# A change to a kernel

A Trainium2 kernel in raw Bass. Each change is traced through the code before it is run; then its result is given, and at the end why.

## The inputs

From the reference program:

~~~python
kernel_name = 'mk_xattn_seq_d4_seqx_r8_91b437'
~~~

The reference program's inputs, by name, type and shape:

~~~text
x: float32 [32, 64, 128]
ctx_1024: float32 [32, 64, 128]
mask_SxS2_ik0: int32 [64, 64]
mask_Bx1x1xS2_if1: int32 [32, 1, 1, 64]
mask_Bx1xSxS2_ff0: float32 [32, 1, 64, 64]
L0_xattn_Wq: float32 [128, 128]
L0_xattn_bq: float32 [128]
L0_xattn_Wk: float32 [128, 128]
L0_xattn_bk: float32 [128]
L0_xattn_Wv: float32 [128, 128]
L0_xattn_bv: float32 [128]
L0_xattn_Wo: float32 [128, 128]
L0_xattn_bo: float32 [128]
L0_xattn_ln_gamma: float32 [128]
L0_xattn_ln_beta: float32 [128]
L1_xattn_self_wq: float32 [128, 128]
L1_xattn_self_bq: float32 [128]
L1_xattn_self_wk: float32 [128, 128]
L1_xattn_self_bk: float32 [128]
L1_xattn_self_wv: float32 [128, 128]
L1_xattn_self_bv: float32 [128]
L1_xattn_self_wo: float32 [128, 128]
L1_xattn_self_bo: float32 [128]
L1_xattn_cross_wq: float32 [128, 128]
L1_xattn_cross_bq: float32 [128]
L1_xattn_cross_wk: float32 [128, 128]
L1_xattn_cross_bk: float32 [128]
L1_xattn_cross_wv: float32 [128, 128]
L1_xattn_cross_bv: float32 [128]
L1_xattn_cross_wo: float32 [128, 128]
L1_xattn_cross_bo: float32 [128]
L1_xattn_ff_w1: float32 [128, 512]
L1_xattn_ff_b1: float32 [512]
L1_xattn_ff_w2: float32 [512, 128]
L1_xattn_ff_b2: float32 [128]
L1_xattn_n1_g: float32 [128]
L1_xattn_n1_b: float32 [128]
L1_xattn_n2_g: float32 [128]
L1_xattn_n2_b: float32 [128]
L1_xattn_n3_g: float32 [128]
L1_xattn_n3_b: float32 [128]
L2_xattn_Wt: float32 [128, 128]
L2_xattn_bt: float32 [128]
L2_xattn_Wv: float32 [128, 128]
L2_xattn_bv: float32 [128]
L2_xattn_Wg: float32 [128, 256]
L2_xattn_bg: float32 [128]
L2_xattn_gamma: float32 [128]
L2_xattn_beta: float32 [128]
L3_xattn_ln1_w: float32 [128]
L3_xattn_ln2_w: float32 [128]
L3_xattn_Wq: float32 [128, 1024]
L3_xattn_Wk: float32 [128, 256]
L3_xattn_Wv: float32 [128, 256]
L3_xattn_Wo: float32 [1024, 128]
L3_xattn_Wgate: float32 [128, 512]
L3_xattn_Wup: float32 [128, 512]
L3_xattn_Wdown: float32 [512, 128]
~~~

## The kernel

This version passes the check below. Parts that the changes do not touch are left out, as marked.

~~~python
from contextlib import ExitStack
import numpy as np
import concourse.bass as bass
from concourse import mybir
F32 = mybir.dt.float32
BF16 = mybir.dt.bfloat16
I32 = mybir.dt.int32
ALU = mybir.AluOpType
ACT = mybir.ActivationFunctionType
AX = mybir.AxisListType
B, S, D = 32, 64, 128
H, DH = 16, 8
GB = 4
GT = GB * S
NG = B // GB
NT = B * S // 128
TG = GT // 128
# ... lines 18 to 20 left out
FT = FF // 128
NKV, HD3 = 4, 64
# ... lines 23 to 28 stand in the diff
    + ["bt", "bvis", "bg", "ln1", "ln2"] + [f"hm{c}" for c in range(4)])}
RV = {n: i for i, n in enumerate(["bo0", "bo1", "bo2", "b2", "g1", "be1", "g2", "be2", "g3", "be3", "g4", "be4", "bv0", "bv1", "bv2"])}
BV = RV["bv0"]
C_ID, C_E2, C_SA, C_SB, C_S2, C_ROPEQ, C_COS, C_SIN, C_END = 0, 128, 256, 384, 512, 640, 768, 832, 896
# ... lines 33 to 35 left out
VIS = 8
WARM = 9
S_BANK, PT_BANK, A_BANK, N_BANK, SUM_BANK = (0, 1, 2, 3), (4, 5), 6, 7, 5
UP_BANK, FIN_BANK, DOWN_BANK = ((1, 2), (3, 0)), 6, 5
RING3 = (7, 4, 1, 2, 3, 0, 6, 5)
KEPT = 3
def constants():
# ... lines 43 to 53 left out
    cos, sin = np.cos(ang).T.astype(np.float32), np.sin(ang).T.astype(np.float32)
    sin = np.concatenate([-sin[:HD3 // 2], sin[HD3 // 2:]], 0)
    c[:, C_ROPEQ:C_ROPEQ + 2 * S] = np.tile(np.concatenate([cos, -sin], 1), (2, 1)) * np.float32(HD3 ** -0.5)
# ... lines 57 to 59 left out
def build(nc, dr, out):
    with ExitStack() as ctx:
        def sb(name, shape, dt=F32):
            return ctx.enter_context(nc.sbuf_tensor(name, shape, dt))
        def sem(name):
            return ctx.enter_context(nc.semaphore(name))
        x_all = sb("x_all", [128, NT, D])
# ... lines 67 to 70 left out
        ctx_t = wide[:, 2048:4096]
        r_op = wide[:, 4096:6144].rearrange("p (a c k) -> p a c k", a=2, c=4)
        k_t = wide[:, 6144:6656].rearrange("p (a k) -> p a k", a=2)
        blocks = sb("blocks", [128, 3584])
        v3 = [blocks[:, n:n + 512].rearrange("p (t n) -> p t n", t=TG) for n in (0, 512, 3072)]
        v_bd = blocks[:, 0:3072].rearrange("p (a b d) -> p a b d", a=3, b=GB * NP)
        q_t = blocks[:, 3072:3584].rearrange("p (a q) -> p a q", a=2)
        late = sb("late", [128, 2 * 8 * GT])
        a3_t = late[:, :].rearrange("p (a n q) -> p a n q", a=2, n=8)
        m3 = late[:, 0:B * S].rearrange("p (b k) -> p b k", b=B)
# ... lines 81 to 87 stand in the diff
        rv = sb("rv", [128, len(RV), D])
        idb = sb("idb", [128, NSEL, 128], BF16)
# ... lines 90 to 115 left out
        a_t = sb("a_t", [128, 2, GT])
        resb = sb("resb", [128, 2, TG, D])
# ... lines 118 to 124 stand in the diff
        pt = shared[:, :].rearrange("p (a r n) -> p a r n", a=2, r=RG)
        h_t = shared[:, 0:2048].rearrange("p (a i q) -> p a i q", a=2, i=FT)
        p3 = sb("p3", [128, 3, 512])
        vpool = sb("vpool", [128, B])
# ... lines 129 to 133 left out
        agm = sb("agm", [128, 2, GB])
        agm2 = sb("agm2", [128, 2, GB])
# ... lines 136 to 143 left out
        fus = sb("fus", [128, 2, GT])
        fused = wide[:, 7168:7680].rearrange("p (a n) -> p a n", a=2)
# ... lines 146 to 152 stand in the diff
        vph = sb("vph", [128, B])
# ... lines 154 to 160 stand in the diff
        msc = sb("msc", [128, NT])
        rsc = sb("rsc", [128, NT])
# ... lines 163 to 170 left out
        h3 = wa[:, :, :, :].rearrange("p a b c -> p (a b c)")[:, 0:FT * GT].rearrange("p (n q) -> p n q", n=FT)
        th = (w1[:, :], w2[:, :, :].rearrange("p a b -> p (a b)"))
# ... lines 173 to 179 stand in the diff
        ident = cst[:, C_ID:C_ID + 128]
# ... lines 181 to 185 left out
            return cv[:, i:i + 1]
# ... lines 187 to 193 stand in the diff
            f_in f_ine f_h f_g f_o f_y f_st f_mv f_ve f_r f_yn f_x f_res
            v_sum v_mean v_pe v_evac v_half g_max g_max2 g_exp g_er g_sc g_gm g_gp g_sig g_w g_fm g_f
            g_st g_mv g_ve g_r g_yn g_yg g_x
            h_sq h_ms h_r h_n p_use d_use a_use c_sq c_ms c_r w_ln d_kc d_kr q_sin q_swap0 q_swap1 q_rot s3 s3m s3x s3e s3s s3r s3n t3 t3e pv3 pv3e
            m_sq m_ms m_r m_n m_th st_out""".split()
        sm = {n: sem(n) for n in names}
        block = ctx.enter_context(nc.Block())
# ... lines 201 to 215 stand in the diff
             ("mg1", -1), ("mu1", -1), ("t0", 0), ("t1", 0)),
        )
        ROUNDS = range(NG + 2)
        EARLY_A = {2: (("k", 0),), 3: (("v", 0), ("l_text", 0)), 4: (("l_text", 1),), 5: (("kt", 0),),
                   6: (("k", 1), ("l_back", 0)), 7: (("l_back", 1),)}
        EARLY_B = {2: (("l_in", 0),), 3: (("l_gate", 0), ("l_in", 1)), 4: (("l_gate", 1),), 6: (("v", 1),), 7: (("in", 0),)}
        EARLY = [use for g in range(NG + 1) for part in (EARLY_A, EARLY_B) for use in part.get(g, ())]
        RAMP = (("q0", 0), ("q1", 0), ("q2", 0), ("q3", 0))
        PER_UNIT = {"s0": "s3x", "s1": "s3x", "t0": "t3e", "t1": "t3e", "pv0": "pv3e", "pv1": "pv3e"}
# ... lines 225 to 231 stand in the diff
        NEARLY = len(EARLY)
        slot = {use: n for n, use in enumerate(order)}
        def filled(what, g):
            return sum(w not in PER_UNIT for w, _ in order[:slot[what, g] + 1])
# ... lines 236 to 239 left out
        def bank_of(what, i):
            return ps[:, ring_bank(slot[what, i]), :]
        def q_rows(g, i):
            m = 2 * (i % 2)
            return q3[g % 2][:, i // 2, m:m + 2, :].rearrange("p m (b q) -> p (m b) q", q=S)
# ... lines 245 to 257 left out
        def _(eng):
# ... lines 259 to 267 left out
            for r in range(RG):
                eng.dma_start(mself[32 * r:32 * r + 32, :, :], dr["mask_self"].rearrange("(s r) k -> r s k", s=2))\
                   .then_inc(sm["ld_m"], 16)
                eng.dma_start(mcross[32 * r:32 * r + 2, :, :], dr["mask_cross"].rearrange("(n b) k -> b n k", b=2))\
                   .then_inc(sm["ld_m"], 16)
            eng.dma_start(w1[:, :], dr["w1"]).then_inc(sm["ld_w"], 16)
            eng.dma_start(w2[:, :, :], dr["w2"].rearrange("(t p) n -> p t n", p=128)).then_inc(sm["ld_w"], 16)
            eng.dma_start(wl2[:, :, :].rearrange("p a b -> p (a b)"), dr["wl2"]).then_inc(sm["ld_w"], 16)
            m3_src = dr["mask_l3"].rearrange("b q k -> q b k")
            for half in range(2):
                eng.dma_start(m3[half * S:(half + 1) * S, :, :], m3_src).then_inc(sm["ld_w3"], 16)
            eng.dma_start(ctx_tok[:, :, :], dr["ctx_tok"].rearrange("(n p) d -> p n d", p=128)).then_inc(sm["ld_w3"], 16)
            for t, n in ((wq3[:, :, :].rearrange("p a b -> p (a b)"), "wq3"),
# ... lines 281 to 284 left out
                eng.dma_start(t, dr[n]).then_inc(sm["ld_w3"], 16)
# ... lines 286 to 299 stand in the diff
                if g + 2 < NG:
                    swap_halves(g + 2)
                eng.wait_ge(*released("md", g))
                eng.dma_start(o_v[:, TG * g:TG * g + TG, :], x_all[:, TG * g:TG * g + TG, :])\
                   .then_inc(sm["st_out"], 16)
            eng.wait_ge(sm["st_out"], 16 * NG)
# ... lines 306 to 309 left out
        def _(pe):
            mm = nc.tensor.matmul
            pe.wait_ge(sm["ones_set"], 1)
            pe.wait_ge(sm["q_abs"], 1)
            mm(QSUM[:, 0:4], ones[:, :], qs[:, :], start=True, stop=True).then_inc(sm["q_sum"], 1)
            for i in range(WARM):
                mm(ps[:, S_BANK[i % 4], 0:128], ones[:, :], ones[:, :], start=True, stop=True)
            pe.wait_ge(sm["ld_small"], 32)
# ... lines 318 to 356 left out
            def scores(w):
# ... lines 358 to 372 left out
                elif ph == 2:
                    for r in range(RG):
                        two = slice(32 * r, 32 * r + 2)
# ... lines 376 to 391 left out
            def transpose_probs(w, r):
# ... lines 393 to 396 left out
                bank = pt_bank(n)
# ... lines 398 to 449 left out
            def mlp_up(g):
                pe.wait_ge(sm["f_ine"], g + 1)
                if g == 0:
                    pe.wait_ge(sm["act_exp"], RG * NW)
                if g >= 2:
                    pe.wait_ge(sm["f_g"], 2 * g - 2)
                for i in range(FT):
                    bank = UP_BANK[g % 2][i // 2]
                    ins = mm(ps[:, bank, (i % 2) * GT:(i % 2) * GT + GT], w1[:, i * 128:i * 128 + 128], in_t[:, g % 2, :],
                             start=True, stop=True, skip_group_check=True)
                    if i % 2:
                        ins.then_inc(sm["f_h"], 1)
            def mlp_down(g):
                pe.wait_ge(sm["f_g"], 2 * g + 2)
                if g == 0:
                    pe.wait_ge(sm["act_pt"], RG * NW)
                if g >= 1:
                    pe.wait_ge(sm["f_y"], g)
                for t in range(TG):
                    for i in range(FT):
                        ins = mm(ps[:, DOWN_BANK, t * 128:t * 128 + 128], h_t[:, g % 2, i, t * 128:t * 128 + 128],
                                 w2[:, i, :], start=(i == 0), stop=(i == FT - 1), skip_group_check=True)
                ins.then_inc(sm["f_o"], 1)
# ... lines 473 to 511 left out
            def part_in(what, g):
# ... lines 513 to 527 left out
                bank = bank_of(what, g)
# ... lines 529 to 555 left out
            def part_gate(g):
                pe.wait_ge(*released("l_text", g))
                bank = bank_of("l_gate", g)
# ... lines 559 to 578 left out
            def take_bank(what, i):
                n = slot[what, i]
                bank = ring_bank(n)
# ... lines 582 to 641 left out
            def transpose3(t):
                take_bank(f"t{t % 2}", t // 2)
                pe.wait_ge(sm["s3n"], t + 1)
                bank = bank_of(f"t{t % 2}", t // 2)
# ... lines 646 to 663 left out
            def use_bank(what, i):
                if what == "s0":
                    scores3(i)
                elif what == "pv0":
                    values3(i)
                elif what in ("t0", "t1"):
# ... lines 670 to 678 stand in the diff
                    mlp_in(g + 1)
                mlp_down(g - 1)
                for use in EARLY_B.get(g, ()):
# ... lines 682 to 687 stand in the diff
                    for use in half(r, h):
                        use_bank(*use)
        @block.scalar
        def _(act):
            A_ = nc.scalar.activation
            act.dma_start(cst[:, 0:128], dr["cst"][:, 0:128]).then_inc(sm["ld_small"], 16)
            act.dma_start(cv[:, :], dr["cv"]).then_inc(sm["ld_small"], 16)
            act.wait_ge(sm["ld_small"], 32)
            A_(idb[:, 0, :], cst[:, 0:128], ACT.Copy).then_inc(sm["cst_bf"], 1)
            act.wait_ge(sm["ld_ctx0"], 16)
            act.dma_start(rv[:, BV:, :].rearrange("p a b -> p (a b)"), dr["rv"][:, BV * D:].partition_broadcast(128))\
               .then_inc(sm["ld_bv"], 16)
            act.dma_start(rv[:, 0:BV, :].rearrange("p a b -> p (a b)"), dr["rv"][:, 0:BV * D].partition_broadcast(128))\
               .then_inc(sm["ld_rv"], 16)
            act.dma_start(cst[:, 128:], dr["cst"][:, 128:]).then_inc(sm["ld_cst"], 16)
            def cast_selectors():
                act.wait_ge(sm["ld_cst"], 16)
                A_(idb[:, 1:, :].rearrange("p a b -> p (a b)"), cst[:, 128:128 * NSEL], ACT.Copy).then_inc(sm["cst_bf"], 1)
# ... lines 706 to 713 left out
            def evac_qk(w):
# ... lines 715 to 717 left out
                A_(k_t[:, w % 2, :], a_bank(w)[:, GT:2 * GT], ACT.Identity, bias=col(f"bk{w // NG}")).then_inc(sm["act_k"], 1)
                if w >= 2:
                    act.wait_ge(sm["pe_s"], w - 1)
                A_(q_t[:, w % 2, :], a_bank(w)[:, 0:GT], ACT.Identity, bias=col(f"bq{w // NG}")).then_inc(sm["act_q"], 1)
            def exps(w, r):
# ... lines 723 to 726 left out
                A_(p3[:, n % 3, :], ps[:, S_BANK[r], :], ACT.Exp, scale=SC8).then_inc(sm["act_exp"], 1)
            def evac_pt(w, r):
# ... lines 729 to 731 left out
                A_(pt[:, w % 2, r, :], pt_bank(RG * w + r), ACT.Copy).then_inc(sm["act_pt"], 1)
            evac_in(0)
            evac_qk(0)
# ... lines 735 to 741 stand in the diff
                if i == 0:
                    ins = A_(vp[:, :], ps[:, S_BANK[1], 0:B], ACT.Identity, bias=col("bvis"))
                else:
                    ins = A_(gv[:, :], ps[:, S_BANK[1], 0:B], ACT.Copy)
                ins.then_inc(sm["v_evac"], 1)
            def f_in(g):
                act.wait_ge(sm["f_in"], g + 1)
                A_(in_t[:, g % 2, :], ps[:, FIN_BANK, 0:GT], ACT.Copy).then_inc(sm["f_ine"], 1)
            def gelu(g):
                if g >= 2:
                    act.wait_ge(sm["f_o"], g - 1)
                for i in range(FT):
                    bank = UP_BANK[g % 2][i // 2]
                    if i % 2 == 0:
                        act.wait_ge(sm["f_h"], 2 * g + i // 2 + 1)
                    ins = A_(h_t[:, g % 2, i, :], ps[:, bank, (i % 2) * GT:(i % 2) * GT + GT], ACT.Gelu, bias=col(f"b1_{i}"))
                    if i % 2:
                        ins.then_inc(sm["f_g"], 1)
            def scale_weights():
                act.wait_ge(sm["ld_w3"], LD_W3)
                for wt in (wk3, wv3):
                    A_(wt[:, :], wt[:, :], ACT.Copy, scale=col("ln1")).then_inc(sm["w_ln"], 1)
            def context_squares(n):
                if n >= 2:
                    act.wait_ge(sm["c_sq"], n - 1)
                A_(sq[:, n % 2, :], ctx_tok[:, n, :], ACT.Square, accum_out=ssc[:, n:n + 1]).then_inc(sm["c_sq"], 1)
            for w in range(NW):
# ... lines 769 to 775 stand in the diff
                exps(w, 0)
# ... lines 777 to 799 left out
            def l2_exp(g):
                gs = g % 2
                act.wait_ge(sm["g_max2"], g + 1)
                act.wait_ge(*released("l_gate", g))
                if g >= 2:
                    act.wait_ge(sm["g_f"], g - 1)
                for b in range(GB):
                    ins = A_(ex[:, gs, b, :], agp[:, gs, GT + b * S:GT + b * S + S], ACT.Exp, bias=agm2[:, gs, b:b + 1],
                             scale=2.0, accum_out=exs[:, gs, b:b + 1])
                ins.then_inc(sm["g_exp"], 1)
            def l2_tanh(g):
                act.wait_ge(sm["g_gp"], g + 1)
                act.wait_ge(sm["v_half"], 1)
                if g >= 2:
                    act.wait_ge(sm["g_w"], g - 1)
                A_(gate[:, g % 2, :], gp[:, g % 2, :], ACT.Tanh, bias=bgh[:, :], scale=0.5).then_inc(sm["g_sig"], 1)
            def sq3(g):
# ... lines 817 to 820 left out
                act.wait_ge(sm["g_x"], g + 1)
# ... lines 822 to 828 stand in the diff
                    act.wait_ge(sm["m_n"], g - 1)
                for i in range(TG):
# ... lines 831 to 837 stand in the diff
                if g >= 2:
                    act.wait_ge(sm["p_use"], filled("in", g - 2))
                for i in range(TG):
                    ins = A_(hn[:, gs, i, :], x_all[:, TG * g + i, :], ACT.Copy, scale=rs3[:, gs, i:i + 1])
                ins.then_inc(sm["h_n"], 1)
            def m_rms(g):
                act.wait_ge(sm["m_r"], g + 1)
                if g >= 2:
                    act.wait_ge(sm["p_use"], filled("m_in", g - 2))
# ... lines 847 to 849 left out
            def read(what, g):
                bank = bank_of(what, g)
                gs = g % 2
                act.wait_ge(sm["p_use"], filled(what, g))
# ... lines 854 to 886 left out
            def m_tanh(g, i):
                act.wait_ge(sm["p_use"], filled(f"mg{i}", g))
                A_(th[i], bank_of(f"mg{i}", g), ACT.Tanh, scale=0.5).then_inc(sm["m_th"], 1)
            def exps3(t):
                act.wait_ge(sm["s3x"], t + 1)
                A_(p3[:, t % 3, :], p3[:, t % 3, :], ACT.Exp).then_inc(sm["s3e"], 1)
            def evac_t3(t):
                act.wait_ge(sm["t3"], t + 1)
                if t >= 2:
                    act.wait_ge(sm["pv3"], t // 2)
                A_(probs_t[:, t % 2, :], bank_of(f"t{t % 2}", t // 2), ACT.Copy).then_inc(sm["t3e"], 1)
            def evac_pv3(t):
                g, u = divmod(t, GB)
                act.wait_ge(sm["pv3"], t // 2 + 1)
                if g >= 2 and u == 0:
                    act.wait_ge(sm["p_use"], filled("out", TG * (g - 2) + 1))
                A_(a3_t[:, g % 2, :, u * S:u * S + S], bank_of(f"pv{t % 2}", t // 2).rearrange("p (a q) -> p a q", q=S), ACT.Copy)\
# ... lines 904 to 931 stand in the diff
                if older:
                    evac_t3(2 * n - 1)
# ... lines 934 to 940 left out
                if r == 1:
# ... lines 942 to 947 stand in the diff
                    rms(r + 1)
                if r + 2 < NG:
                    read("l_text", r + 2)
# ... lines 951 to 1014 left out
            read("l_back", 0)
            f_in(7)
            l2_tanh(1)
            gelu(6)
# ... lines 1019 to 1027 stand in the diff
                second_half(r)
        @block.vector
# ... lines 1030 to 1035 stand in the diff
            def ln0(g):
                dve.wait_ge(sm["ld_x" if g >= 2 else "ld_x0"], 16)
                if g >= 2:
                    dve.wait_ge(sm["ln0"], g - 1)
                for t in range(TG):
# ... lines 1041 to 1049 stand in the diff
                for args in ((qg[:, 0, :], QSUM[:, 0:4], 1.0 / (D * D), None, ALU.mult),
                             (qg[:, 1, :], qg[:, 0, :], Q_EPS, None, ALU.add),
                             (qg[:, 2, :], qg[:, 1, :], 0.5, None, ALU.mult),
                             (qg[:, 3, :], qg[:, 1, :], -0.5, None, ALU.mult)):
                    V.tensor_scalar(*args).then_inc(sm["q_gam"], 1)
                    n += 1
                    dve.wait_ge(sm["q_gam"], n)
            def quantise(i):
# ... lines 1058 to 1060 left out
                V.tensor_scalar(neg, w, qg[:, 3, i:i + 1], qg[:, 0, i:i + 1], ALU.is_lt, ALU.mult).then_inc(sm["q_gc"], 1)
                dve.wait_ge(sm["q_gc"], 3 * i + 1)
                V.tensor_tensor(pos, pos, neg, ALU.subtract).then_inc(sm["q_gc"], 1)
                dve.wait_ge(sm["q_gc"], 3 * i + 2)
                V.tensor_tensor(pos, pos, w, ALU.subtract).then_inc(sm["q_gc"], 1)
                dve.wait_ge(sm["q_gc"], 3 * i + 3)
                V.tensor_tensor(w, w, pos, ALU.add).then_inc(sm["quant"], 1)
# ... lines 1068 to 1073 left out
            def halves():
                dve.wait_ge(sm["v_evac"], 2)
                V.tensor_scalar(vph[:, :], vp[:, :], 0.5, None, ALU.mult)
                V.tensor_scalar(bgh[:, :], col("bg"), 0.5, None, ALU.mult).then_inc(sm["v_half"], 1)
            def masks():
                dve.wait_ge(sm["ld_m"], LD_M)
# ... lines 1080 to 1085 stand in the diff
                    dve.wait_ge(sm["pz"], 5)
                    dve.wait_ge(sm["ld_bv"], 16)
# ... lines 1088 to 1126 left out
            def layer_norm(src, n, s, gs, st=st, mv=mv, veps=veps):
                for t in range(TG):
# ... lines 1129 to 1137 stand in the diff
                dve.wait_ge(sm["pe_o"], w + 1)
                dve.wait_ge(sm["pool_res"], w + 1)
                src = N[:, 0:GT].rearrange("p (t d) -> p t d", d=D)
# ... lines 1141 to 1147 left out
                V.tensor_tensor(y[:, ws, :, :], src, resb[:, ws, :, :], ALU.add).then_inc(sm["dve_y"], 1)
# ... lines 1149 to 1177 left out
            def ffn_rows(g):
                gs = g % 2
                dve.wait_ge(sm["f_r"], g + 1)
                for t in range(TG):
                    ins = V.scalar_tensor_tensor(yg[:, gs, t, :], y[:, gs, t, :], mv[:, gs, t, 0:1], rv[:, RV["g3"], :],
                                                 ALU.subtract, ALU.mult)
                ins.then_inc(sm["f_yn"], 1)
                dve.wait_ge(sm["f_yn"], g + 1)
                for t in range(TG):
                    ins = V.scalar_tensor_tensor(x_all[:, TG * g + t, :], yg[:, gs, t, :], rstd[:, gs, t:t + 1],
                                                 rv[:, RV["be3"], :], ALU.mult, ALU.add)
                ins.then_inc(sm["f_x"], 1)
# ... lines 1190 to 1201 left out
            for w in range(NW + 2):
# ... lines 1203 to 1222 left out
                if w - 2 >= NG:
# ... lines 1224 to 1236 stand in the diff
                    context_mean()
            NL = 2 * NG
            def l2_max(g):
                gs = g % 2
                dve.wait_ge(*released("l_gate", g))
# ... lines 1242 to 1248 stand in the diff
                if g >= 2:
                    dve.wait_ge(sm["g_f"], g - 1)
                V.reciprocal(exr[:, gs, :], exs[:, gs, :]).then_inc(sm["g_er"], 1)
                dve.wait_ge(sm["g_er"], g + 1)
                dve.wait_ge(sm["v_half"], 1)
                V.tensor_tensor(gvr[:, gs, :], exr[:, gs, :], gv[:, g * GB:g * GB + GB], ALU.mult)
                V.tensor_tensor(vpr[:, gs, :], exr[:, gs, :], vph[:, g * GB:g * GB + GB], ALU.mult).then_inc(sm["g_sc"], 1)
            def l2_weigh(g):
                gs = g % 2
                dve.wait_ge(sm["g_sig"], g + 1)
                V.scalar_tensor_tensor(wvis[:, gs, :], gate[:, gs, :], 1.0, ex[:, gs, :, :].rearrange("p b k -> p (b k)"),
                                       ALU.add, ALU.mult).then_inc(sm["g_w"], 1)
            def l2_stats(g):
                dve.wait_ge(*released("l_back", g))
# ... lines 1263 to 1272 left out
            def l2_rows(g):
# ... lines 1274 to 1280 left out
                for t in range(TG):
                    V.scalar_tensor_tensor(x_all[:, TG * g + t, :], yn2[:, gs, t, :], rstd2[:, gs, t:t + 1],
# ... lines 1283 to 1306 stand in the diff
                    dve.wait_ge(sm["d_kr"], g)
                    dve.wait_ge(sm["p_use"], filled("kt", g - 1))
                half = HD3 // 2
                k = kk[:, :, :].rearrange("p t (n d) -> p (t n) d", d=HD3)
                kcv = kc[:, :, :].rearrange("p t (n d) -> p (t n) d", d=HD3)
                ksv = ks[:, :, :].rearrange("p t (n d) -> p (t n) d", d=HD3)
                n = TG * NKV
                V.tensor_tensor(kcv, k, cst[:, C_COS:C_COS + HD3].unsqueeze(1).to_broadcast([128, n, HD3]), ALU.mult)
                for j in range(2):
                    tab = cst[:, C_SIN + j * half:C_SIN + j * half + half].unsqueeze(1).to_broadcast([128, n, half])
                    ins = V.tensor_tensor(ksv[:, :, j * half:j * half + half], k[:, :, (1 - j) * half:(2 - j) * half], tab,
                                          ALU.mult)
                ins.then_inc(sm["d_kc"], 1)
# ... lines 1320 to 1331 left out
            def read(what, g):
                dve.wait_ge(sm["p_use"], filled(what, g))
                if what[0] == "q":
                    ins = read_q(g, int(what[1]))
                elif what == "out":
                    ins = read_out(g)
                elif what == "md":
                    ins = read_x(what, g)
                elif what[1] == "g":
                    ins = read_gate(g, int(what[2]))
                else:
                    ins = read_up(g, int(what[2]))
                ins.then_inc(sm["d_use"], 1)
            def smax3(t):
                bank = bank_of(f"s{t % 2}", t // 2).rearrange("p (a k) -> p a k", k=S)
                dve.wait_ge(sm["s3"], t // 2 + 1)
                if t >= 3:
                    dve.wait_ge(sm["s3n"], t - 2)
                V.tensor_reduce(mx3[:, t % 3, :], bank, AX.X, ALU.max).then_inc(sm["s3m"], 1)
                dve.wait_ge(sm["s3m"], t + 1)
                V.tensor_tensor(p3[:, t % 3, :].rearrange("p (a k) -> p a k", k=S), bank,
                                mx3[:, t % 3, :].unsqueeze(2).to_broadcast([128, NP, S]), ALU.subtract)\
                    .then_inc(sm["s3x"], 1)
            def sum3(t):
                dve.wait_ge(sm["s3e"], t + 1)
                V.tensor_reduce(sm3[:, t % 3, :], p3[:, t % 3, :].rearrange("p (a k) -> p a k", k=S), AX.X, ALU.add)\
                    .then_inc(sm["s3s"], 1)
# ... lines 1359 to 1384 stand in the diff
                live = r < NG
# ... lines 1386 to 1409 left out
                if r + 2 < NG:
                    l2_max(r + 2)
# ... lines 1412 to 1423 stand in the diff
                if r + 2 < NG:
                    l2_weigh(r + 2)
# ... lines 1426 to 1440 left out
            def ahead_of_sum(g):
                if g == 2:
                    rotate_k(0)
# ... lines 1444 to 1451 stand in the diff
                if g == 3:
                    l2_gate(0)
                    l2_max(1)
                if g == 4:
                    l2_weigh(0)
# ... lines 1457 to 1465 stand in the diff
                    ffn_sum(g)
                ahead_of_rows(g)
                if g < NG - 2:
# ... lines 1469 to 1476 stand in the diff
            for r in ROUNDS[1:]:
# ... lines 1478 to 1480 left out
        def _(pool):
            P = nc.gpsimd
            def rsqrt(dst, src, n, done):
                P.tensor_tensor(dst, src, neghalf[:, 0:n], ALU.pow).then_inc(done, 1)
            P.memset(neghalf[:, :], -0.5).then_inc(sm["pz"], 1)
            P.memset(mcross[:, :, :], 0).then_inc(sm["pz"], 1)
            P.memset(v_bd[:, :, :, :], 0.0).then_inc(sm["pz"], 1)
            pool.wait_ge(sm["pz"], 3)
            for j in range(2):
                P.memset(v_bd[j * S:j * S + S, :, :, 16 + j:17 + j], 1.0).then_inc(sm["pz"], 1)
                pool.wait_ge(sm["pz"], 4 + j)
            def ln0_r(g):
                pool.wait_ge(sm["ln0_ve"], g + 1)
# ... lines 1494 to 1589 left out
            def probs3(t):
# ... lines 1591 to 1593 left out
                P.tensor_tensor(probs[:, t % 2, :].rearrange("p (a k) -> p a k", k=S),
                                p3[:, t % 3, :].rearrange("p (a k) -> p a k", k=S),
# ... lines 1596 to 1605 stand in the diff
                P.tensor_tensor(kc[:, :, :], kc[:, :, :], ks[:, :, :], ALU.add).then_inc(sm["d_kr"], 1)
            def l2_logits(g):
                gs = g % 2
                pool.wait_ge(sm["g_sc"], g + 1)
                if g >= 2:
                    pool.wait_ge(sm["g_sig"], g - 1)
                cells = gp[:, gs, :].rearrange("p (b k) -> p b k", k=S)
                P.tensor_tensor(cells, ex[:, gs, :, :], gvr[:, gs, :].unsqueeze(2).to_broadcast([128, GB, S]), ALU.mult)\
                    .then_inc(sm["g_gm"], 1)
                pool.wait_ge(sm["g_gm"], g + 1)
                P.tensor_tensor(gp[:, gs, :], gp[:, gs, :], agp[:, gs, 0:GT], ALU.add).then_inc(sm["g_gp"], 1)
            def l2_fuse(g):
                gs = g % 2
                pool.wait_ge(sm["g_w"], g + 1)
                if g >= 2:
                    pool.wait_ge(sm["p_use"], filled("l_back", g - 2))
                P.tensor_tensor(fus[:, gs, :].rearrange("p (b k) -> p b k", k=S),
                                wvis[:, gs, :].rearrange("p (b k) -> p b k", k=S),
                                vpr[:, gs, :].unsqueeze(2).to_broadcast([128, GB, S]), ALU.mult).then_inc(sm["g_fm"], 1)
                pool.wait_ge(sm["g_fm"], g + 1)
                P.tensor_tensor(fus[:, gs, :], fus[:, gs, :], xl_t[:, gs, :], ALU.add).then_inc(sm["g_f"], 1)
# ... lines 1627 to 1631 left out
            def rms_power(g):
                pool.wait_ge(sm["h_ms"], g + 1)
                rsqrt(rs3[:, g % 2, :], ms3[:, g % 2, :], TG, sm["h_r"])
            def m_rms_power(g):
# ... lines 1636 to 1654 stand in the diff
                    l2_rstd(r + 1)
# ... lines 1656 to 1677 left out
            def ahead_of_power(g):
# ... lines 1679 to 1682 left out
                if g == 5:
# ... lines 1684 to 1686 left out
                    l2_fuse(1)
                if g == 6:
# ... lines 1689 to 1695 stand in the diff
                    f_res(g + 2)
                pool.wait_ge(sm["f_ve"], g + 1)
                rsqrt(rstd[:, g % 2, :], veps[:, g % 2, :], TG, sm["f_r"])
# ... lines 1699 to 1752 left out
~~~

## The check

Each version is built for the chip and then run in the instruction-level simulator with its race detector on. The run must end, and the outputs must be finite and agree with the reference within bounds. A version can fail by a data race, a semaphore race, a deadlock, NaN or inf, wrong values, a read of memory that it has not written, or a refusal by the build. The simulator fills memory that was never written with NaN and refuses most reads of bytes that still belong to an earlier tile.

## Change 1, to the kernel above

~~~diff
--- before.py
+++ after.py
@@ -23,6 +23,7 @@
 NQ3 = H // 2
 MASKED = -float(2 ** 60)
 LN_EPS, RMS_EPS, Q_EPS = 1e-5, 1e-6, 1e-5
+RMS_SCALE = D ** -0.5
 SC8 = float(DH) ** -0.5
 CV = {n: i for i, n in enumerate(
     ["g0", "b0"] + [f"{k}{p}" for p in range(NPH) for k in ("bq", "bk")] + [f"b1_{i}" for i in range(FT)]
@@ -81,7 +82,8 @@
         mcross = late[:, B * S:B * S + NT * S].bitcast(I32).rearrange("p (n k) -> p n k", k=S)
         ctx_tok = sb("ctx_tok", [128, NT, D])
         q3 = [t.rearrange("p (a m q) -> p a m q", a=2, m=4) for t in (wide[:, 0:2048], q3x[:, :])]
-        q_sin, q_swap = (ctx_tok[:, n:n + 8, :].rearrange("p (a m) d -> p a (m d)", a=2) for n in (0, 8))
+        q_sin = blocks[:, 1024:3072].rearrange("p (i n) -> p i n", i=4)
+        q_swap = ctx_tok[:, :, :].rearrange("p (i m) d -> p i (m d)", i=4)
         kk = sb("kk", [128, TG, NK3])
         cst = sb("cst", [128, C_END])
         cv = sb("cv", [128, len(CV)])
@@ -118,7 +120,7 @@
         y = sb("y", [128, 2, TG, D])
         yg = sb("yg", [128, 2, TG, D])
         st = sb("st", [128, 2, TG, 6])
-        mv = sb("mv", [128, 2, TG, 2])
+        mv = sb("mv", [128, 2, TG, 3])
         veps = sb("veps", [128, 2, TG])
         rstd = sb("rstd", [128, 2, TG])
         shared = sb("shared", [128, 4096])
@@ -146,7 +148,7 @@
         yn2 = wide[:, 7680:8192].rearrange("p (a t d) -> p a t d", a=2, t=TG)
         xl_t = a_t
         st2 = sb("st2", [128, 2, TG, 6])
-        mv2 = sb("mv2", [128, 2, TG, 2])
+        mv2 = sb("mv2", [128, 2, TG, 3])
         veps2 = sb("veps2", [128, 2, TG])
         rstd2 = sb("rstd2", [128, 2, TG])
         agp = o_t
@@ -154,7 +156,7 @@
         bgh = sb("bgh", [128, 1])
         sq = sb("sq", [128, 2, D])
         first_exp = sb("first_exp", [128, 1])
-        ss3 = sb("ss3", [128, 2, TG])
+        ss3 = sb("ss3", [128, 2, TG, 2])
         ms3 = sb("ms3", [128, 2, TG])
         rs3 = sb("rs3", [128, 2, TG])
         ssc = sb("ssc", [128, NT])
@@ -173,7 +175,7 @@
         hm_t = in_t
         hm = a_tok
         sqm = y[:, 0, :, :]
-        ssm = sb("ssm", [128, 2, TG])
+        ssm = sb("ssm", [128, 2, TG, 2])
         msm = sb("msm", [128, 2, TG])
         rsm = sb("rsm", [128, 2, TG])
         ps = ctx.enter_context(nc.psum_tensor("ps", [128, 8, 512], F32))
@@ -187,7 +189,7 @@
         head_masks = cv[:, CV["hm0"]:CV["hm0"] + 4]
         def row(name, n=TG):
             return rv[:, RV[name], :].unsqueeze(1).to_broadcast([128, n, D])
-        names = """ld_x0 ld_x ld_small ld_cst ld_bv ld_rv ld_w0 ld_wa ld_ctx0 ld_ctx ld_w ld_m ld_w3 cst_bf quant q_sum q_abs q_gam q_gc ones_set pz
+        names = """ld_x0 ld_x ld_small ld_cst ld_bv ld_rv ld_w0 ld_wa ld_ctx0 ld_ctx ld_w ld_m ld_w3 cst_bf quant q_sum q_abs q_gam q_gc ones_set eps_set pz
             ln0_mv ln0_ve ln0_r ln0 m_bias m3_split
             pe_in act_in pe_qk act_q act_k pool_k pe_v dve_v pe_s dve_max pe_sm act_exp pe_pt act_pt pe_pv dve_ot
             dve_rc dve_atok dve_at pe_o pool_res dve_y dve_st dve_mv dve_ve pool_r pool_yn pool_yg pool_x
@@ -201,15 +203,15 @@
         HALVES = (
             (("s0", 0), ("s1", 0), ("pv0", -1), ("pv1", -1), ("l_in", 2), ("md", -2), ("l_text", 2), ("k", 2), ("out", -1),
              ("l_gate", 2), ("t0", 0), ("in", 1), ("t1", 0), ("q0", 1), ("q1", 1)),
-            (("s0", 0), ("s1", 0), ("pv0", -1), ("pv1", -1), ("m_in", -1), ("kt", 2), ("q2", 1), ("q3", 1),
+            (("s0", 0), ("s1", 0), ("q2", 1), ("q3", 1), ("pv0", -1), ("pv1", -1), ("m_in", -1), ("kt", 2),
              ("out", -1), ("v", 2), ("mg0", -1), ("mu0", -1), ("l_back", 2), ("t0", 0), ("mg1", -1), ("mu1", -1), ("t1", 0)),
         )
         OPENING = (
-            (("s0", 0), ("s1", 0), ("kt", 1), ("k", 2), ("l_in", 2), ("s0", 1), ("s1", 1), ("v", 2), ("in", 1),
-             ("t0", 0), ("q0", 1), ("q1", 1), ("t1", 0), ("l_text", 2)),
-            (("l_gate", 2), ("pv0", -1), ("pv1", -1), ("q2", 1), ("q3", 1), ("t0", 0), ("out", -1), ("t1", 0),
-             ("l_back", 2), ("kt", 2)),
+            (("l_in", 2), ("v", 2), ("l_text", 2), ("in", 1), ("l_gate", 2), ("s0", 0), ("s1", 0), ("q0", 1), ("q1", 1),
+             ("s0", 1), ("s1", 1), ("q2", 1), ("q3", 1), ("k", 2), ("t0", 0), ("t1", 0)),
+            (("kt", 1), ("pv0", -1), ("pv1", -1), ("l_back", 2), ("t0", 0), ("out", -1), ("t1", 0)),
         )
+        SECOND = (HALVES[0][:5] + (("kt", 1),) + HALVES[0][5:], HALVES[1])
         ENDING = (
             (("pv0", -1), ("pv1", -1), ("out", -1), ("md", -2)),
             (("s0", 0), ("s1", 0), ("pv0", -1), ("pv1", -1), ("m_in", -1), ("out", -1), ("mg0", -1), ("mu0", -1),
@@ -225,7 +227,7 @@
         UNITS = (*PER_UNIT, "out")
         BY_ACT = ("in", "l_in", "l_text", "l_gate", "l_back", "k", "kt", "v", "m_in")
         def half(r, h):
-            steps = (OPENING if r == 0 else ENDING if (r, h) >= (NG - 1, 1) else HALVES)[h]
+            steps = (OPENING if r == 0 else SECOND if r == 1 else ENDING if (r, h) >= (NG - 1, 1) else HALVES)[h]
             uses = [(what, 2 * r + h + d if what in UNITS else r + d) for what, d in steps]
             return [(what, i) for what, i in uses if 0 <= i < (2 * NG if what in UNITS else NG)]
         order = [*EARLY, *RAMP, *(use for r in ROUNDS for h in range(2) for use in half(r, h))]
@@ -286,14 +288,15 @@
             o_v = out.rearrange("(n p) d -> p n d", p=128)
             def swap_halves(g):
                 half = HD3 // 2
-                for n in range(4 * g, 4 * g + 4):
-                    eng.wait_ge(sm["q_sin"], n + 1)
-                    if n >= 2:
-                        eng.wait_ge(sm["q_rot"], n - 1)
+                for a in range(2):
+                    eng.wait_ge(sm["q_sin"], 4 * g + 2 * a + 2)
+                    if g >= 1:
+                        eng.wait_ge(sm["q_rot"], 4 * (g - 1) + 2 * a + 2)
+                    two = slice(2 * a, 2 * a + 2)
                     for i in range(4):
                         to, of = half * i, half * (i ^ 1)
-                        eng.dma_start(q_swap[to:to + half, n % 2, :], q_sin[of:of + half, n % 2, :])\
-                           .then_inc(sm[f"q_swap{n % 2}"], 16)
+                        eng.dma_start(q_swap[to:to + half, two, :], q_sin[of:of + half, two, :])\
+                           .then_inc(sm[f"q_swap{a}"], 16)
             swap_halves(0)
             swap_halves(1)
             for g in range(NG):
@@ -670,9 +673,8 @@
                     transpose3(2 * i + int(what[1]))
                 elif what not in PER_UNIT:
                     fill(what, i)
-            for g in range(2, NG + 1):
-                if g < NG:
-                    mlp_up(g)
+            for g in range(2, NG):
+                mlp_up(g)
                 for use in EARLY_A.get(g, ()):
                     fill(*use)
                 if g + 1 < NG:
@@ -682,6 +684,7 @@
                     fill(*use)
             for use in RAMP:
                 fill(*use)
+            mlp_down(NG - 1)
             pe.wait_ge(sm["m3_split"], M3_SPLIT)
             for r in ROUNDS:
                 for h in range(2):
@@ -735,7 +738,7 @@
             evac_in(1)
             evac_qk(1)
             def vis_mean():
-                act.wait_ge(sm["v_sum"], 1)
+                act.wait_ge(sm["v_sum"], 2)
                 A_(vmean[:, :], vpool[:, :], ACT.Copy, scale=1.0 / S).then_inc(sm["v_mean"], 1)
             def vis_out(i):
                 act.wait_ge(sm["v_pe"], i + 1)
@@ -769,7 +772,7 @@
                 last, older = w >= 1, w >= 2
                 if w == 4:
                     cast_selectors()
-                if w == 5:
+                if w == VIS:
                     vis_mean()
                 if last:
                     evac_pt(w - 1, 3)
@@ -822,7 +825,7 @@
                 for i in range(TG):
                     if g >= 1:
                         act.wait_ge(sm["h_sq"], TG * (g - 1) + i + 1)
-                    A_(sq[:, i, :], x_all[:, TG * g + i, :], ACT.Square, accum_out=ss3[:, g % 2, i:i + 1]).then_inc(sm["h_sq"], 1)
+                    A_(sq[:, i, :], x_all[:, TG * g + i, :], ACT.Square, scale=RMS_SCALE, accum_out=ss3[:, g % 2, i, 0:1]).then_inc(sm["h_sq"], 1)
             def m_sq(g):
                 act.wait_ge(*released("out", TG * g + 1))
                 if g >= 2:
@@ -831,7 +834,7 @@
                     n = TG * g + i
                     if n >= 2:
                         act.wait_ge(sm["m_sq"], n - 1)
-                    A_(sqm[:, i % 2, :], x_all[:, n, :], ACT.Square, accum_out=ssm[:, g % 2, i:i + 1]).then_inc(sm["m_sq"], 1)
+                    A_(sqm[:, i % 2, :], x_all[:, n, :], ACT.Square, scale=RMS_SCALE, accum_out=ssm[:, g % 2, i, 0:1]).then_inc(sm["m_sq"], 1)
             def rms(g):
                 gs = g % 2
                 act.wait_ge(sm["h_r"], g + 1)
@@ -904,28 +907,27 @@
                     .then_inc(sm["pv3e"], 1)
             def opening():
                 A_(first_exp[:, :], neghalf[:, 0:1], ACT.Exp)
-                read("kt", 1)
+                read("l_in", 2)
+                read("v", 2)
+                read("l_text", 2)
                 sq3(1)
+                rms(1)
+                read("in", 1)
+                read("l_gate", 2)
                 exps3(0)
-                read("k", 2)
-                read("l_in", 2)
                 exps3(1)
-                rms(1)
-                read("v", 2)
-                read("in", 1)
-                evac_t3(0)
+                l2_exp(2)
                 exps3(2)
                 exps3(3)
+                read("k", 2)
+                evac_t3(0)
                 evac_t3(1)
-                read("l_text", 2)
-                read("l_gate", 2)
+                read("kt", 1)
+                l2_tanh(2)
                 evac_pv3(0)
-                l2_exp(2)
                 evac_pv3(1)
+                read("l_back", 2)
                 evac_t3(2)
-                l2_tanh(2)
-                read("l_back", 2)
-                read("kt", 2)
             def first_half(r):
                 n = 2 * r
                 live, older = r < NG, 0 <= n - 1 < 2 * NG
@@ -942,6 +944,8 @@
                     sq3(2)
                 if r + 2 < NG:
                     read("l_in", r + 2)
+                if r == 1:
+                    read("kt", 2)
                 if live:
                     exps3(2 * n + 1)
                 if r + 1 < NG:
@@ -1019,9 +1023,9 @@
             read("v", 1)
             read("l_back", 1)
             sq3(0)
-            gelu(7)
             rms(0)
             read("in", 0)
+            gelu(7)
             opening()
             for r in ROUNDS[1:]:
                 first_half(r)
@@ -1030,6 +1034,10 @@
         def _(dve):
             V = nc.vector
             V.memset(ones[:, :], 1.0).then_inc(sm["ones_set"], 1)
+            for eps, tile in ((LN_EPS, mv[:, :, :, 2]), (LN_EPS, mv2[:, :, :, 2]), (RMS_EPS, ss3[:, :, :, 1]),
+                              (RMS_EPS, ssm[:, :, :, 1])):
+                V.memset(tile, eps).then_inc(sm["eps_set"], 1)
+            dve.wait_ge(sm["eps_set"], 4)
             dve.wait_ge(sm["ld_w0"], 16)
             V.tensor_reduce(qs[:, :], wa[:, 0, :, :], AX.X, ALU.add, apply_absolute_value=True).then_inc(sm["q_abs"], 1)
             dve.wait_ge(sm["q_sum"], 1)
@@ -1041,9 +1049,9 @@
                     V.bn_stats(st[:, g % 2, t, :], x_all[:, TG * g + t, :]).then_inc(sm["ln0_mv"], 1)
                 for t in range(TG):
                     dve.wait_ge(sm["ln0_mv"], 4 * g + 1 + t)
-                    V.bn_aggr(mv[:, g % 2, t, :], st[:, g % 2, t, :]).then_inc(sm["ln0_mv"], 1)
+                    V.bn_aggr(mv[:, g % 2, t, 0:2], st[:, g % 2, t, :]).then_inc(sm["ln0_mv"], 1)
                 dve.wait_ge(sm["ln0_mv"], 4 * g + 4)
-                V.tensor_scalar(veps[:, g % 2, :], mv[:, g % 2, :, 1], LN_EPS, None, ALU.add).then_inc(sm["ln0_ve"], 1)
+                V.tensor_reduce(veps[:, g % 2, :], mv[:, g % 2, :, 1:3], AX.X, ALU.add).then_inc(sm["ln0_ve"], 1)
             def scales():
                 dve.wait_ge(sm["q_sum"], 1)
                 n = 0
@@ -1080,6 +1088,13 @@
                 dve.wait_ge(sm["ld_cst"], 16)
                 V.tensor_scalar(bself[:, :, :], mself[:, :, :], 0.0, MASKED, ALU.is_equal, ALU.mult)
                 V.tensor_scalar(bcross[:, :, :], mcross[:, :, :], 0.0, MASKED, ALU.is_equal, ALU.mult).then_inc(sm["m_bias"], 1)
+            def visual_sums(i):
+                if i == 0:
+                    dve.wait_ge(sm["ld_ctx0"], 16)
+                    dve.wait_ge(sm["ld_ctx"], 16)
+                b = slice(i * B // 2, (i + 1) * B // 2)
+                V.tensor_reduce(vpool[:, b], ctx_t[:, :].rearrange("p (b k) -> p b k", k=S)[:, b, :], AX.X, ALU.add)\
+                    .then_inc(sm["v_sum"], 1)
             def evac_v(w):
                 dve.wait_ge(sm["pe_v"], w + 1)
                 if w == 0:
@@ -1129,9 +1144,9 @@
                     V.bn_stats(st[:, gs, t, :], src(t)).then_inc(sm[s + "st"], 1)
                 for t in range(TG):
                     dve.wait_ge(sm[s + "st"], TG * n + t + 1)
-                    V.bn_aggr(mv[:, gs, t, :], st[:, gs, t, :]).then_inc(sm[s + "mv"], 1)
+                    V.bn_aggr(mv[:, gs, t, 0:2], st[:, gs, t, :]).then_inc(sm[s + "mv"], 1)
                 dve.wait_ge(sm[s + "mv"], TG * n + TG)
-                V.tensor_scalar(veps[:, gs, :], mv[:, gs, :, 1], LN_EPS, None, ALU.add).then_inc(sm[s + "ve"], 1)
+                V.tensor_reduce(veps[:, gs, :], mv[:, gs, :, 1:3], AX.X, ALU.add).then_inc(sm[s + "ve"], 1)
             def residual(w):
                 ph, g = divmod(w, NG)
                 ws = w % 2
@@ -1224,13 +1239,10 @@
                     residual_norm(w - 2)
                 if w - 2 == NW - 2:
                     pass_rows(w - 2)
-                if w == 2:
-                    dve.wait_ge(sm["ld_ctx0"], 16)
-                    dve.wait_ge(sm["ld_ctx"], 16)
-                    V.tensor_reduce(vpool[:, :], ctx_t[:, :].rearrange("p (b k) -> p b k", k=S), AX.X, ALU.add)\
-                        .then_inc(sm["v_sum"], 1)
-                if w == 4:
+                if w == 5:
                     masks()
+                if w in (6, 7):
+                    visual_sums(w - 6)
                 if w == VIS + 2:
                     halves()
                 if w == NW - 3:
@@ -1242,7 +1254,7 @@
                 V.tensor_reduce(agm[:, gs, :], agp[:, gs, GT:2 * GT].rearrange("p (b k) -> p b k", k=S), AX.X, ALU.max)\
                     .then_inc(sm["g_max"], 1)
                 dve.wait_ge(sm["g_max"], g + 1)
-                V.tensor_scalar(agm2[:, gs, :], agm[:, gs, :], -2.0, None, ALU.mult).then_inc(sm["g_max2"], 1)
+                V.tensor_reduce(agm2[:, gs, :], agm[:, gs, :].unsqueeze(2).to_broadcast([128, GB, 2]), AX.X, ALU.add, negate=True).then_inc(sm["g_max2"], 1)
             def l2_gate(g):
                 gs = g % 2
                 dve.wait_ge(sm["g_exp"], g + 1)
@@ -1283,24 +1295,25 @@
                                            rv[:, RV["be4"], :], ALU.mult, ALU.add).then_inc(sm[("g_yg", "g_x")[t]], 1)
             def rms_mean(g):
                 dve.wait_ge(sm["h_sq"], TG * g + TG)
-                V.tensor_scalar(ms3[:, g % 2, :], ss3[:, g % 2, :], 1.0 / D, RMS_EPS, ALU.mult, ALU.add)\
+                V.tensor_reduce(ms3[:, g % 2, :], ss3[:, g % 2, :, :], AX.X, ALU.add)\
                     .then_inc(sm["h_ms"], 1)
             def m_rms_mean(g):
                 dve.wait_ge(sm["m_sq"], TG * g + TG)
-                V.tensor_scalar(msm[:, g % 2, :], ssm[:, g % 2, :], 1.0 / D, RMS_EPS, ALU.mult, ALU.add)\
+                V.tensor_reduce(msm[:, g % 2, :], ssm[:, g % 2, :, :], AX.X, ALU.add)\
                     .then_inc(sm["m_ms"], 1)
+            def q_times(g, i, to, c):
+                tab = cst[:, C_ROPEQ + c * S:C_ROPEQ + c * S + S].unsqueeze(1).to_broadcast([128, 2 * GB, S])
+                return V.tensor_tensor(to, bank_of(f"q{i}", g).rearrange("p (b q) -> p b q", q=S), tab, ALU.mult)
+            def sine(g, a):
+                if g >= 1:
+                    dve.wait_ge(sm[f"q_swap{a}"], 64 * g)
+                for i in range(2 * a, 2 * a + 2):
+                    dve.wait_ge(sm["p_use"], filled(f"q{i}", g))
+                    q_times(g, i, q_sin[:, i, :].rearrange("p (b q) -> p b q", q=S), 1).then_inc(sm["q_sin"], 1)
             def read_q(g, i):
-                n = 4 * g + i
-                cos, sin = (cst[:, C_ROPEQ + c * S:C_ROPEQ + c * S + S].unsqueeze(1).to_broadcast([128, 2 * GB, S])
-                            for c in range(2))
-                bank = bank_of(f"q{i}", g).rearrange("p (b q) -> p b q", q=S)
-                if n >= 2:
-                    dve.wait_ge(sm[f"q_swap{n % 2}"], 64 * (n // 2))
-                V.tensor_tensor(q_sin[:, n % 2, :].rearrange("p (b q) -> p b q", q=S), bank, sin, ALU.mult)\
-                    .then_inc(sm["q_sin"], 1)
                 if g >= 2 and i == 0:
                     dve.wait_ge(sm["s3"], TG * (g - 1))
-                return V.tensor_tensor(q_rows(g, i), bank, cos, ALU.mult)
+                return q_times(g, i, q_rows(g, i), 0)
             def rotate_k(g):
                 dve.wait_ge(*released("k", g))
                 if g >= 1:
@@ -1359,26 +1372,28 @@
                 dve.wait_ge(sm["s3s"], t + 1)
                 V.reciprocal(rc3[:, t % 3, :], sm3[:, t % 3, :]).then_inc(sm["s3r"], 1)
             def opening():
+                rms_mean(1)
+                rotate_k(1)
+                l2_max(2)
                 smax3(0)
                 smax3(1)
-                rms_mean(1)
+                sine(1, 0)
                 sum3(0)
                 sum3(1)
-                smax3(2)
-                smax3(3)
                 read("q0", 1)
                 read("q1", 1)
-                l2_max(2)
+                smax3(2)
+                l2_gate(2)
+                smax3(3)
+                sine(1, 1)
+                read("q2", 1)
+                read("q3", 1)
+                l2_weigh(2)
                 sum3(2)
                 sum3(3)
                 rotate_k(2)
-                l2_gate(2)
-                read("q2", 1)
-                read("q3", 1)
+                read("out", 0)
                 ffn_rows(NG - 2)
-                read("out", 0)
-                l2_weigh(2)
-                ffn_rows(NG - 1)
                 l2_stats(2)
             def first_half(r):
                 n = 2 * r
@@ -1412,12 +1427,16 @@
                 if r + 2 < NG:
                     rotate_k(r + 2)
                     l2_gate(r + 2)
+                if r == 1:
+                    ffn_rows(NG - 1)
             def second_half(r):
                 n = 2 * r + 1
                 live = r < NG
                 if r + 1 < NG:
+                    sine(r + 1, 0)
                     read("q0", r + 1)
                     read("q1", r + 1)
+                    sine(r + 1, 1)
                 if live:
                     smax3(2 * n)
                     smax3(2 * n + 1)
@@ -1444,8 +1463,6 @@
                 if g == 5:
                     l2_stats(0)
                     l2_weigh(1)
-                if g == 6:
-                    rms_mean(0)
             def ahead_of_rows(g):
                 if g == 2:
                     l2_max(0)
@@ -1457,9 +1474,9 @@
                     l2_gate(1)
                 if g == 5:
                     l2_rows(0)
+                    rms_mean(0)
                 if g == 6:
                     l2_stats(1)
-                    rotate_k(1)
             for g in range(NG - 1):
                 ahead_of_sum(g)
                 if g >= 1:
@@ -1469,8 +1486,10 @@
                     ffn_rows(g)
                 if g == 0:
                     pass_rows(NW - 1)
-            for i in range(4):
-                read(f"q{i}", 0)
+            for a in range(2):
+                sine(0, a)
+                read(f"q{2 * a}", 0)
+                read(f"q{2 * a + 1}", 0)
             ffn_sum(NG - 1)
             l2_rows(1)
             opening()
@@ -1596,10 +1615,9 @@
                                 rc3[:, t % 3, :].unsqueeze(2).to_broadcast([128, NP, S]), ALU.mult)\
                     .then_inc(sm["s3n"], 1)
             def turn_q(g, i):
-                n = 4 * g + i
-                pool.wait_ge(sm[f"q_swap{n % 2}"], 64 * (n // 2 + 1))
+                pool.wait_ge(sm[f"q_swap{i // 2}"], 64 * (g + 1))
                 pool.wait_ge(*released(f"q{i}", g))
-                P.tensor_tensor(q_rows(g, i), q_rows(g, i), q_swap[:, n % 2, :].rearrange("p (b q) -> p b q", q=S), ALU.add)\
+                P.tensor_tensor(q_rows(g, i), q_rows(g, i), q_swap[:, i, :].rearrange("p (b q) -> p b q", q=S), ALU.add)\
                     .then_inc(sm["q_rot"], 1)
             def sum_k(g):
                 pool.wait_ge(sm["d_kc"], g + 1)
@@ -1636,19 +1654,22 @@
                 pool.wait_ge(sm["m_ms"], g + 1)
                 rsqrt(rsm[:, g % 2, :], msm[:, g % 2, :], TG, sm["m_r"])
             def opening():
-                for i in range(4):
-                    turn_q(0, i)
+                turn_q(0, 0)
+                turn_q(0, 1)
                 rms_power(1)
+                turn_q(0, 2)
+                turn_q(0, 3)
+                sum_k(1)
                 probs3(0)
                 probs3(1)
+                l2_logits(2)
                 turn_q(1, 0)
                 turn_q(1, 1)
                 probs3(2)
                 probs3(3)
-                l2_logits(2)
+                l2_fuse(2)
                 turn_q(1, 2)
                 turn_q(1, 3)
-                l2_fuse(2)
                 sum_k(2)
             def first_half(r):
                 if 1 <= r < NG - 1:
@@ -1689,7 +1710,6 @@
                     rms_power(0)
                 if g == 7:
                     l2_rstd(1)
-                    sum_k(1)
             for g in range(NG):
                 ahead_of_power(g)
                 if 1 <= g < NG - 2:
~~~

### Trace

**1. Hunks in order.**
- Adds `RMS_SCALE`.
- `q_sin` moves to `blocks[:, 1024:3072]` and `q_swap` to all of `ctx_tok`, four slots each.
- `mv`, `mv2`, `ss3` and `ssm` gain an eps column.
- `eps_set` is new.
- `HALVES`, `OPENING`, the new `SECOND` and `half` reorder bank use.
- `swap_halves` works in pairs.
- `mlp_down(7)` moves behind `RAMP`.
- `vis_mean` waits for 2, at w=8.
- The Squares are scaled.
- ACT: `opening` is reordered, `read("kt", 2)` goes to round 1, and `gelu(7)` runs after `read("in", 0)`.
- DVE: eps memsets, reduces in place of `tensor_scalar`, split `visual_sums`, `masks` at w=5, `sine`, and a new opening; `rms_mean(0)`, `rotate_k(1)` and `ffn_rows(7)` move.
- Pool: `turn_q`, `opening` and `sum_k(1)` move.

**2. Eps columns.** Is column 2 of `mv` set before it is read? `V.memset(tile, eps)` covers `mv[:, :, :, 2]`, both slots and both t, and `dve.wait_ge(sm["eps_set"], 4)` stands before all other DVE statistics work. `bn_aggr` now writes `0:2`, so the eps survives. The reduce over `mv[:, gs, :, 1:3]` is [128,2,2] to [128,2], variance plus eps. For rms, (x·D^-0.5)² summed is the mean; `accum_out` writes column 0, and column 1 holds RMS_EPS. Reading both columns waits on `h_sq` or `m_sq` and the earlier eps wait. Values agree.

**3. `agm2`.** A step-0 broadcast [128,4,2] added gives 2·max. With `negate=True` taken on the result, this is −2·max, as before. All operands are fp32 in SBUF, so the forms are legal for VectorE.

**4. q_sin memory.** Does `blocks` 1024:3072 still hold live data? `v3` occupies 0:512, 512:1024 and 3072:3584, so there is no overlap. `v_bd` covers 0:3072, last read by PE in the attention phase. `sine(0, a)` waits `p_use` for q0, a later matmul on the same PE; the Trainium skill (TensorE) states that matmuls complete in program order, so those reads are over. `q_swap` is 16·128 = 4×512 columns. Its DMA follows `q_sin` increments, later still than the old DVE write into `ctx_tok`. The full list of `ctx_tok` readers is left out; the printed one is `context_squares`.

**5. Swap semaphores, g=0, 1, 7.**
- g=0: a=0 waits `q_sin` ≥ 2, a=1 waits 4; each sends four DMAs, +64.
- g=1: waits 6 and 8, with `q_rot` ≥ 2 and 4, so the old `q_swap` slots have been consumed.
- g=7: waits 30 and 32, `q_rot` 26 and 28.

DVE overwrites `q_sin` for g only at `q_swap{a}` ≥ 64g, when all earlier DMA reads have landed. Could DMAs of two rounds share a count? Round g's DMAs issue after `sine(g, a)`, which waited for 64g, so only one batch of four is in flight and the waits are on its full total. `turn_q(g, i)` waits 64(g+1) on `i // 2`. Consistent.

**6. The FFN tail.** `rms_mean(0)` now blocks DVE at g=5 until ACT runs `sq3(0)`. Can ACT get there? ACT first does f_in(7), l2_tanh(1), gelu(6), read v 1 and l_back 1. `l2_tanh(1)` needs `l2_gate(1)`, which DVE issues before the g=5 block. l_back 1 needs `l2_weigh(1)`, in `ahead_of_sum(5)`, also earlier. PE reaches l_back 1 after mlp_down(5) and mlp_up(7): `f_y` ≥ 5 and `f_g` ≥ 12 are available. `sq3(0)` needs `l2_rows(0)`, just before `rms_mean(0)`. Pool's `rms_power(0)` at g=6 needs `f_ve` 6 first, given by `ffn_sum(5)`. No cycle.

**7. mlp_down(7) after RAMP.** PE: in 0, q0..q3, then `f_g` ≥ 16. ACT: rms(0), read in 0, gelu(7). gelu(7) does not wait for q. DVE does the sines and reads of g=0, then `ffn_sum(7)`; Pool passes `f_ve` 8 and starts `opening`. Does RAMP take a bank still in use by gelu(7), banks 3 and 0? `ring_bank` and most of `take_bank` are left out. If the ring starts at RAMP, q0..q3 take 7, 4, 1, 2, and l_in 2 and v 2 take 3 and 0 after `mlp_down(7)` has waited `f_g` 16. Bank 5 would go to in 1, which follows `rms_mean(1)`, behind `ffn_sum(7)` on DVE. This start is an assumption.

**8. Use counters.** `released` relies on each reader's order matching `order`. Opening, ACT uses: l_in 2, v 2, l_text 2, in 1, l_gate 2, k 2, kt 1, l_back 2; ACT reads in exactly this order. DVE uses: q0..q3 of 1, out 0; DVE agrees. Round 1: `SECOND` puts kt after l_in; r+1 gives kt 2, and ACT reads l_in 3 then kt 2. Half 1 then gives kt 3. Each kt appears once.

**9. Opening, waits by hand.** With eight banks, l_gate 2 follows q0, s0 follows q1, q0 of 1 follows q3, k 2 follows s0, and t1 follows q0 of 1.
- `l2_max(2)` waits ACT l_gate 2, after in 1, rms(1), and Pool `rms_power(1)`; that stands after two turns fed by finished sines.
- smax3(0) follows; ACT exps3(0), exps3(1), l2_exp(2); DVE sums and reads q0, q1.
- PE reaches scores unit 1, then q2, q3, k 2.
- `l2_gate(2)` feeds Pool `l2_logits(2)`; ACT tanh(2) follows kt 1, whose `sum_k(1)` precedes probs3(0).
- `l2_weigh(2)`, then sum3(2), sum3(3), then probs3 and `l2_fuse(2)`, then l_back 2.
- `rotate_k(2)` waits kt 1 and k 2, both earlier.

No ring closes.

**10. Later halves.** `sine(r+1, 1)` waits q2 and q3 before smax3. PE now issues them after s0, s1 and before pv; q2 reuses l_gate's bank and q3 reuses t0's, both first-half uses. At r=6, with filtered uses, q2 follows out and q3 t0. Neither needs this half's smax3.

**11. ffn_rows(7) late.** It reads `y[:, 1]`. `sqm` is `y[:, 0]`, last read before `m_sq(0)` by `ffn_rows(6)`; that precedes `read("out", 1)`, which `m_sq(0)` waits for. `l_in 7` falls in round 5, well after. `rotate_k(1)` precedes ACT's `read("k", 2)`; that read's own guard is left out.

**12. Visual sums.** ACT at w=8 waits `v_sum` 2, given at the end of DVE w=7. Does DVE 7 need ACT's blocked `evac_pt(7, 3)`? Its visible older work is w−2 = 5; the middle lines are left out, and the `w - 1` stage would need only pt of 6, done in ACT's w=7. The halves cover batches 0:16 and 16:32. `masks` one trip later has its consumer in hidden code.

**13. Weighing.** No printed line yields a fault. The riskiest new access is `q_sin` over `v_bd`, closed by `dve.wait_ge(sm["p_use"], filled(f"q{i}", g))`. Remaining doubt sits in the hidden bank guards around RAMP and in the narrowed v_sum distance. The forecast is a pass.

Verdict before the run: it passes the check (chance of passing: 77 in 100).

### Result

The version passed the check. It also gave the right result on a Trainium2 chip.

## Why change 1 passed

A near version deadlocked:

~~~text
DeadlockException: Deadlock detected!
simulate(): machine quiescent with 18 timeline(s) still parked — deadlock:
  Core 0: PL waits for DVE, DVE waits for PL.
  Core 0: PL is stuck at I-8779 (TensorTensor, kernel.py:1613): s3r (Sem215) is 0 and must be >= 1. DVE I-7548 (Reciprocal, kernel.py:1373) would add 1, but comes 6 instructions after I-7537, where DVE is stuck; 31 more instructions would add to it.
  Core 0: DVE is stuck at I-7537 (Tensor
~~~

From that version to this one:

~~~diff
--- before.py
+++ after.py
@@ -1379,12 +1379,12 @@
                 smax3(1)
                 sine(1, 0)
+                sum3(0)
+                sum3(1)
                 read("q0", 1)
                 read("q1", 1)
+                smax3(2)
                 l2_gate(2)
-                smax3(2)
                 smax3(3)
                 sine(1, 1)
-                sum3(0)
-                sum3(1)
                 read("q2", 1)
                 read("q3", 1)
~~~

The tightest place is the three-slot softmax ring in DVE's `opening`. `smax3(3)` reuses the slot of unit 0 and obeys `if t >= 3:` / `dve.wait_ge(sm["s3n"], t - 2)`, so it needs `s3n` at 1. Pool's `probs3(0)` gives that only after `s3r` reaches 1, from the `V.reciprocal` in `sum3(0)`. DVE runs its queue in order, so `sum3(0)` must stand before `smax3(3)`. This version issues `sum3(0)` and `sum3(1)` straight after `sine(1, 0)`; the kernel before the change also had both sums ahead of `smax3(3)`.

The near version put both sums after `sine(1, 1)`, behind `smax3(3)`. Its message shows Pool stuck on `s3r` "is 0 and must be >= 1" and the Reciprocal that would add 1 behind DVE's stuck instruction. The message is cut before naming DVE's semaphore; the reduce in `smax3(3)` is likely, since `s3n` is the unmet Pool wait there. The printed lines put the Reciprocal five compute instructions after that reduce, the message six; a separate wait instruction may account for it.

The rule, that a slot's consumer chain must not sit behind its own reuse on one queue, comes from the code and is confirmed by the message. The near order on a chip was not run, but the same waits would stall it.

The trace in hindsight. Step 9 decided it, but only in part: it walks the opening with "DVE sums and reads q0, q1" in the right order, yet never tests the `s3n` wait of `smax3(3)`, the one the near version broke. The recounts hold: `q_sin` waits 2 and 4, then 30 and 32; `q_rot` 26 and 28; `l_gate` 2 eight uses after `q0`; at r=6 `q2` on `out` and `q3` on `t0`. Step 7 rested on an assumed ring start, steps 9 and 10 on a hidden `ring_bank`, step 11 on a hidden guard and step 12 on left-out middle lines. The pass settles these doubts for the simulated run, and the chip gave the right result.

To carry over. When an opening is reordered on an in-order engine that reuses a ring of three slots, check that every instruction leading to a slot's release stands ahead of the one that waits to reuse it, following the chain through the other engine.
